# A change to a kernel

A Trainium2 kernel in Tile. Each change is traced through the code before it is run; then its result is given, and at the end why.

## The kernel

This version passes the check below. Parts that the changes do not touch are left out, as marked.

~~~python
from contextlib import ExitStack
import concourse.bass as bass
import concourse.tile as tile
from concourse import mybir
from concourse._compat import with_exitstack
from concourse.masks import make_identity
F32 = mybir.dt.float32
BF16 = mybir.dt.bfloat16
F16 = mybir.dt.float16
I32 = mybir.dt.int32
AF = mybir.ActivationFunctionType
OP = mybir.AluOpType
AX = mybir.AxisListType
SP = mybir.EngineType.SP
UNCHECKED = dict(skip_runtime_bounds_check_because="made on the chip within its bounds")
P = 128
N = 256
NC = 2
D = 768
KD = D // P
NE = 4096
NREL = 3
# ... lines 23 to 46 left out
def graph_ffn_stack_kernel(ctx: ExitStack, tc: tile.TileContext, a: dict, out: bass.AP):
# ... lines 48 to 50 left out
    wpool = ctx.enter_context(tc.tile_pool(name="weights", bufs=4))
# ... lines 52 to 62 left out
    def acc2(name="acc"):
        return psacc.tile([P, 2, 512], F32, tag="acc", name=name)
    def st(shape, name, dtype=F32, bufs=2):
        return small.tile(shape, dtype, tag=name, name=name, bufs=bufs)
    def load_w(src, name):
        K, M = src.shape
        kc = K // P
        view = src.rearrange("(c p) n -> p c n", p=P)
        if kc * M <= KD * D:
            t = wpool.tile([P, kc, M], F32, tag="w", name=name)
            nc.sync.dma_start(t, view)
            return lambda k, lo, hi: t[:, k, lo:hi]
        if kc > KD:
            h = kc // 2
            ts = []
            for i in range(2):
                t = wpool.tile([P, h, M], F32, tag="w", name=f"{name}_{i}")
                nc.sync.dma_start(t, view[:, i * h:(i + 1) * h, :])
                ts.append(t)
            return lambda k, lo, hi: ts[k // h][:, k % h, lo:hi]
        h = M // 2
        ts = []
        for i in range(2):
            t = wpool.tile([P, kc, h], F32, tag="w", name=f"{name}_{i}")
            nc.sync.dma_start(t, view[:, :, i * h:(i + 1) * h])
            ts.append(t)
        return lambda k, lo, hi: ts[lo // h][:, k, lo - (lo // h) * h:hi - (lo // h) * h]
    pin = tc.keep_in_program_order
    def mm_t(ps, w, lo, xT, kcs, start=True, stop=True, fixed=False):
# ... lines 92 to 95 left out
    def mm_n(acc, w, xT, kcs, c, m, stop=True):
# ... lines 97 to 101 left out
    def halves(t):
        return t.rearrange("p (a n) -> p a n", a=2)
# ... lines 104 to 113 left out
        at = COL_AT[name] + i
# ... lines 115 to 157 left out
    def rank_mask(v, n, k, name):
# ... lines 159 to 161 left out
        own = v[:, :, :, None].to_broadcast([P, NC, n, n])
# ... lines 163 to 168 left out
        mask = st([P, NC, n], name)
        nc.vector.tensor_scalar(mask, rank, float(k), None, op0=OP.is_lt)
# ... lines 171 to 192 left out
    def attention(pool, qT, kT, v, ctxT):
# ... lines 194 to 228 left out
        ahead = [weigh(0), weigh(1)]
# ... lines 230 to 233 left out
    def gat(pool, xl, H, C, asrc, adst, cnt, neg, clamp, post):
        hc = H * C
        a2 = st([P, 2, NC, H], f"gat_a{H}")
        for w, row in enumerate((asrc, adst)):
            for c in range(NC):
                tmp = pool.tile([P, hc], F32, tag="gat_tmp", name="gat_tmp")
# ... lines 240 to 290 left out
    held = ctx.enter_context(tc.tile_pool(name="keep", bufs=1, space=bass.MemoryType.DRAM))
    kept = held.tile([P, NC, N], F32, name="kept")
    dram = rel_ctx.enter_context(tc.tile_pool(name="dram", bufs=2, space=bass.MemoryType.DRAM))
    with tc.tile_pool(name="g0", bufs=1) as g0, tc.tile_pool(name="g0t", bufs=2) as g0t, \
            tc.tile_pool(name="g0s", bufs=3) as g0s, tc.tile_pool(name="g0w", bufs=5) as g0w:
# ... lines 296 to 322 left out
        with tc.tile_pool(name="graph", bufs=1) as gp, tc.tile_pool(name="onehot", bufs=5) as oh:
# ... lines 324 to 334 left out
            accs = [acc2(f"cnt_acc{s}") for s in range(NC)]
            last = NE // P - 1
# ... lines 337 to 407 left out
        def q_terms(w, c, i):
# ... lines 409 to 415 left out
            def place(parts):
                for j in range(2):
                    b, r = c * 2 + j, slice(j * 64, (j + 1) * 64)
                    nc.sync.dma_start(ga[0:64, b, fs], parts[r, 0, :])
                    nc.sync.dma_start(ga[64:P, b, fs], parts[r, 1, :])
                    for u in range(2):
                        nc.sync.dma_start(gb[0:64, u, b, fs], parts[r, 2, :])
            split3(ps, "qg", place)
            yield
        def node_terms(w, hT, c, i):
# ... lines 426 to 432 left out
            def place(parts):
                rows = dram.tile([P, 3, 384], BF16, tag="rows", name="hg_rows")
                nc.sync.dma_start(rows, parts)
                j0 = 0
                if c == 0:
                    j0 = 1
                    for u in range(2):
                        for s in range(3):
                            nc.sync.dma_start(gb[64 + s * 16:80 + s * 16, u, 0, fs], parts[u * 16:(u + 1) * 16, s, :])
                v = rows.rearrange("(j u n) s d -> u s n j d", j=4, u=2)
                for u in range(2):
                    for s in range(3):
                        nc.sync.dma_start(gb[64 + s * 16:80 + s * 16, u, c * 4 + j0:(c + 1) * 4, fs], v[u, s][:, j0:, :])
# ... lines 446 to 467 left out
        def blend(hT, qiT, nT, qy, c):
            cs = slice(c * P, (c + 1) * P)
            als = []
            def take():
                for i in range(2):
                    als.append(g0s.tile([P, 576], F32, tag="stg", name="al")[:, :384])
                    pin(nc.scalar.copy(als[i], al_ps[c][i]))
            first, gap = (3, 9) if c == 0 else (2, 1)
            later(1, take)
            for t in range(3):
# ... lines 478 to 482 left out
                def turn_up(t=t, th=th, ks=ks, sg=sg):
                    tag = "sd" if c == 0 or t == 0 else "al"
                    sg.append(one_bank(tag, "ps_blend")[:, :256].rearrange("p (k n) -> p k n", k=2))
# ... lines 486 to 497 left out
                later(first + gap * t, turn_up)
                later(first + gap * t + (c == 0), weigh)
                later(first + gap * t + 2 * (c == 0), mix)
# ... lines 501 to 511 left out
        def run(*gens):
            for g in gens:
                for _ in g:
# ... lines 515 to 521 left out
        for layer in range(2):
# ... lines 523 to 536 left out
            wa = load_w(a["L0_gnn_WqAT"], "w_qa")
            wb = load_w(a["L0_gnn_WqBT"], "w_qb")
# ... lines 539 to 541 left out
            if layer == 0:
                ws = [load_w(a["L0_gnn_W_rel2"][r], "w_rel") for r in range(NREL)]
# ... lines 544 to 557 left out
            def form(b, f):
                fs = slice(f * P, (f + 1) * P)
                g = wtile("gate", (NPB, LQ))
                for u in range(2):
                    acc = acc2("gate_acc")
# ... lines 563 to 571 left out
            def total(b, f, g):
                pin(nc.vector.tensor_reduce(qiT[:, f, b * NPB:(b + 1) * NPB], g, AX.X, OP.add))
# ... lines 574 to 578 left out
            for n, (b, f) in enumerate(units):
                q = qT[:, f, b * LQ:(b + 1) * LQ]
                if n % 3 == 2:
                    at = (n // 3) % 4 * LQ
                    q_ps = qy[:, at:at + LQ]
                    pin(nc.scalar.copy(q_ps, q))
                g = form(b, f)
                if n % 3 != 2:
                    pin(nc.gpsimd.tensor_tensor(g, g, q[:, None, :].to_broadcast([P, NPB, LQ]), OP.mult))
                    waiting.append((b, f, g))
                    continue
                late, waiting = waiting, []
                if before is not None:
                    total(*before)
                total(*late[0])
                pin(nc.vector.tensor_tensor(g, g, q_ps[:, None, :].to_broadcast([P, NPB, LQ]), OP.mult))
                total(b, f, g)
                before = late[1]
            total(*before)
            for _ in beside:
                steps[0] += 1
                flush()
            hT, more = nT, []
            if layer == 0:
                w_root = load_w(a["L0_gnn_W_root2"], "w_root")
                w_ga = load_w(a["L0_gnn_WgAT"], "w_ga")
                zs = [wtile("z", (NC, D)) for _ in range(NREL)]
                more = [(r, c, i) for c in range(NC) for r in range(NREL) for i in range(2)]
# ... lines 607 to 610 left out
            while pending or more:
                steps[0] += 1
                flush()
                if more:
                    r, c, i = more.pop(0)
# ... lines 616 to 620 left out
    rows = ctx.enter_context(tc.tile_pool(name="rows", bufs=6))
# ... lines 622 to 627 left out
    def row(name):
        src = a[name]
        t = rows.tile([P, 1024], F32, tag="row", name="row")[:, :src.shape[0]]
        nc.gpsimd.dma_start(t, src.partition_broadcast(P))
        return t
    with tc.tile_pool(name="f0", bufs=4) as f0, tc.tile_pool(name="f0t", bufs=5) as f0t, \
            tc.tile_pool(name="f0a", bufs=3) as f0a:
# ... lines 635 to 644 left out
        before = f0a.tile([P, NC, N], F32, name="before", bufs=1)
        for c in range(NC):
            bi = f0a.tile([P, N], I32, name="before_i", bufs=2)
# ... lines 648 to 653 left out
        at = SMALL_AT["L0_ffn_br"]
        nc.scalar.activation(sc, ps, AF.Sigmoid, bias=smalls[:, at:at + 1])
        own = f0a.tile([P, NC], F32, name="own", bufs=1)
        mask = f0a.tile([P, NC], F32, name="mask", bufs=1)
        keep = f0a.tile([P, NC], F32, name="keep", bufs=1)
        wcol = f0a.tile([P, NC], F32, name="wcol", bufs=1)
        for c in range(NC):
# ... lines 661 to 663 left out
            nc.vector.tensor_reduce(own[:, c:c + 1], t1[:, :P], AX.X, OP.add)
            nc.vector.tensor_scalar(t1, sc, own[:, c:c + 1], None, op0=OP.is_lt)
            nc.vector.scalar_tensor_tensor(t2, sc, own[:, c:c + 1], before[:, c, :], op0=OP.is_equal, op1=OP.mult)
            nc.vector.tensor_tensor(t1, t1, t2, OP.add)
            nc.vector.tensor_reduce(mask[:, c:c + 1], t1, AX.X, OP.add)
        top = float(max(1, int(round(0.15 * N))))
        nc.vector.tensor_scalar(keep, mask, top, None, op0=OP.is_ge)
        nc.vector.tensor_scalar(mask, mask, top, None, op0=OP.is_lt)
        tot = st([P, 1], "sc_tot")
        nc.vector.tensor_reduce(tot, sc, AX.X, OP.add)
        nc.vector.tensor_scalar(tot, tot, 1e-6, None, op0=OP.add)
        nc.vector.reciprocal(tot, tot)
        nc.vector.tensor_scalar(wcol, own, tot, None, op0=OP.mult)
# ... lines 677 to 684 left out
        for dst, wn in ((aT, "L0_ffn_Wq"), (kT, "L0_ffn_Wk")):
            w = load_w(a[wn], "w_qk")
# ... lines 687 to 694 left out
        w = load_w(a["L0_ffn_Wv"], "w_v")
        bv = row("L0_ffn_bv")
        for c in range(NC):
            acc = acc2("v_acc")
            mm_n(acc, w, nT, KD, c, D)
            nc.vector.tensor_tensor(halves(v[:, c, :]), acc[:, :, :384], halves(bv), OP.add)
# ... lines 701 to 706 left out
        w = load_w(a["L0_ffn_Wo"], "w_o")
        bo = row("L0_ffn_bo")
        for c in range(NC):
            acc = acc2("o_acc")
            mm_n(acc, w, cT, KD, c, D)
            nc.vector.tensor_tensor(halves(ao[:, c, :]), acc[:, :, :384], halves(bo), OP.add)
            nc.vector.tensor_scalar(ao[:, c, :], ao[:, c, :], mask[:, c:c + 1], None, op0=OP.mult)
            nc.vector.tensor_tensor(ao[:, c, :], ao[:, c, :], hs[:, c, :], OP.add)
        w = load_w(a["L0_ffn_Wm"], "w_m")
        bm = row("L0_ffn_bm")
        for c in range(NC):
            acc = acc2("m_acc")
            mm_n(acc, w, mT, KD, c, D)
            nc.vector.tensor_tensor(halves(hh[:, c, :]), acc[:, :, :384], halves(bm), OP.add)
# ... lines 721 to 726 left out
        w = load_w(a["L0_ffn_W1"], "w_f1")
# ... lines 728 to 732 left out
        w = load_w(a["L0_ffn_W2"], "w_f2")
        bf2 = row("L0_ffn_bf2")
        for c in range(NC):
            nc.vector.tensor_tensor(hh[:, c, :], hh[:, c, :], bf2, OP.add)
            nc.vector.tensor_tensor(x[:, c, :], x[:, c, :], hh[:, c, :], OP.add)
            acc = acc2("f2_acc")
            mm_n(acc, w, fT, 3, c, D)
            nc.vector.tensor_tensor(halves(x[:, c, :]), acc[:, :, :384], halves(x[:, c, :]), OP.add)
    def place(pool, mask, room):
        pos = bank("ps_pos")
        for c in range(NC):
            for q in range(c + 1):
                pin(nc.tensor.matmul(pos[:, c * 8:(c + 1) * 8], upper if q == c else ones, mask[:, q, :],
                                     start=q == 0, stop=q == c))
        for q in range(NC):
            pin(nc.tensor.matmul(pos[:, 16:24], ones, mask[:, q, :], start=q == 0, stop=q == NC - 1))
        at = pool.tile([P, NC, 8], F32, name="slot_at")
        nc.vector.scalar_tensor_tensor(at.rearrange("p c e -> p (c e)"), mask.rearrange("p c e -> p (c e)"), -1024.0,
                                       pos[:, :16], op0=OP.mult, op1=OP.add)
        hot = room.bitcast(BF16).rearrange("p (c e n) -> p c e n", c=NC, e=8)
        for e in range(8):
            for c in range(NC):
# ... lines 755 to 761 stand in the diff
            for c in range(NC):
                pin(nc.tensor.matmul(ps[:, e:e + 1], hot[:, c, e, h * P:(h + 1) * P], token[:, c:c + 1],
                                     start=c == 0, stop=c == NC - 1))
        return ps[:, :8]
    def dispatch(pool, cw, mask, hot, known):
        def tmp(shape, name, dtype=F32):
            return pool.tile(shape, dtype, name=name)
        pos, total = known[:, :16], known[:, 16:24]
        second = tmp([P, 8], "slots_second")
        nc.vector.tensor_copy(second, find(hot, 1))
        gt = tmp([P, 8, 8], "most_gt")
        eq = tmp([P, 8, 8], "most_eq")
        other = total[:, None, :].to_broadcast([P, 8, 8])
        own = total[:, :, None].to_broadcast([P, 8, 8])
        nc.vector.tensor_tensor(gt, other, own, OP.is_gt)
        nc.vector.tensor_tensor(eq, other, own, OP.is_equal)
        nc.vector.tensor_tensor(eq, eq, tri, OP.mult)
        nc.vector.tensor_tensor(gt, gt, eq, OP.add)
        rank = tmp([P, 8], "most_rank")
        nc.vector.tensor_reduce(rank, gt, AX.X, OP.add)
        is_j = tmp([P, 3, 8], "most_is")
        for j in range(3):
            nc.vector.tensor_scalar(is_j[:, j, :], rank, float(j), None, op0=OP.is_equal)
        both = tmp([P, 2, 3, 8], "most_both")
        nc.vector.tensor_tensor(both[:, 0], is_j, by_128[:, None, :].to_broadcast([P, 3, 8]), OP.mult)
# ... lines 787 to 801 stand in the diff
        for c in range(NC):
            nc.vector.tensor_scalar(v[:, c, :], pos[:, c * 8:(c + 1) * 8], float(P), None, op0=OP.is_ge)
            nc.vector.scalar_tensor_tensor(v[:, c, :], jump, 7.0 * P, v[:, c, :], op0=OP.add, op1=OP.mult)
            nc.vector.tensor_tensor(v[:, c, :], v[:, c, :], by_128, OP.add)
            nc.vector.tensor_tensor(v[:, c, :], pos[:, c * 8:(c + 1) * 8], v[:, c, :], OP.add)
        lo, hi = tmp([P, NC, 8], "row_lo"), tmp([P, NC, 8], "row_hi")
        flat = [t.rearrange("p c e -> p (c e)") for t in (v, mask, lo, hi)]
        nc.vector.scalar_tensor_tensor(flat[2], flat[1], -8192.0, flat[0], op0=OP.mult, op1=OP.add)
        nc.vector.scalar_tensor_tensor(flat[3], flat[1], 8192.0, flat[0], op0=OP.mult, op1=OP.add)
        ends = tmp([P, NC, 2], "row_ends")
        nc.vector.tensor_reduce(ends[:, :, 0], lo, AX.X, OP.min)
        nc.vector.tensor_reduce(ends[:, :, 1], hi, AX.X, OP.max)
        rows = tmp([P, NC, 2], "rows", I32)
        nc.vector.tensor_scalar(rows[:, :, 0], ends[:, :, 0], 8192.0, None, op0=OP.add)
        nc.vector.tensor_scalar(rows[:, :, 1], ends[:, :, 1], -8192.0, None, op0=OP.add)
        weights = tmp([P, NC, 2], "row_w")
        for i, t in enumerate((lo, hi)):
            nc.vector.tensor_tensor(t, t, ends[:, :, i, None].to_broadcast([P, NC, 8]), OP.is_equal)
            nc.vector.tensor_tensor(t, t, cw, OP.mult)
            nc.vector.tensor_reduce(weights[:, :, i], t, AX.X, OP.add)
# ... lines 822 to 828 stand in the diff
                pin(nc.tensor.matmul(acc[:, i, :384], gT[:, k, c * P:(c + 1) * P], w(k, i * 384, (i + 1) * 384),
                                     start=k == 0, stop=False))
            pin(nc.tensor.matmul(acc[:, i, :384], cwT[:, c * P:(c + 1) * P], b[:, i * 384:(i + 1) * 384],
                                 start=False, stop=True))
    def take_rows(dst, table, index):
        nc.gpsimd.indirect_dma_start(dst, None, table, bass.IndirectOffsetOnAxis(index, 0))
    def tile_t(pool, xg, name):
        t = pool.tile([P, KD, P], F32, name=name)
        for k in range(0, KD, 3):
            ps = bank("ps_xg")[:, :384].rearrange("p (k n) -> p k n", k=3)
            for j in range(3):
                pin(nc.tensor.transpose(ps[:, j, :], xg[:, (k + j) * P:(k + j + 1) * P], ident))
            nc.scalar.copy(t[:, k:k + 3, :], ps)
        return t
    def down_tile(gT, w, y):
        for i in range(2):
# ... lines 845 to 847 left out
            nc.scalar.copy(y[:, i * 384:(i + 1) * 384], ps)
    def add_rows(gathered, ys, rows, weights):
        table = ys.rearrange("e p d -> (e p) d")
        for c in range(NC):
            for j in range(2):
                y = gathered("yg")
                take_rows(y, table, rows[:, c, j:j + 1])
                nc.vector.scalar_tensor_tensor(x[:, c, :], y, weights[:, c, j:j + 1], x[:, c, :], op0=OP.mult, op1=OP.add)
    moe = ctx.enter_context(tc.tile_pool(name="moe", bufs=1))
    sel = moe.tile([72, 8, P], BF16, name="sel")
    nc.vector.memset(sel, 0.0)
    for g in range(3):
        r = slice(g * 32, g * 32 + 8)
        nc.vector.tensor_copy(sel[r], ident[r, g * 32:g * 32 + 8, None].to_broadcast([8, 8, P]))
    def bias_rows(name, n, w):
        out = moe.tile([72, w, n * P], BF16, name=f"{name}_rows")
        with tc.tile_pool(name="biases", bufs=1) as bp:
# ... lines 865 to 867 left out
            turned = bp.tile([m, P], F32, name="b_turned")
            nc.vector.tensor_copy(turned, ps[:m, :P])
            stored = held.tile([m, P], F32, name=f"{name}_stored")
            nc.gpsimd.dma_start(stored, turned)
# ... lines 872 to 887 left out
    def pick_bias(pool, is_j, j):
        of_e = pool.tile([P, D], F32, tag="y", name="sel_e").bitcast(BF16)[:72, :8 * P].rearrange("p (e s) -> p e s", e=8)
        nc.vector.tensor_tensor(of_e, sel, is_j[:72, j, :, None].to_broadcast([72, 8, P]), OP.mult)
        t = pool.tile([72, P], BF16, name="sel_j", bufs=1)
        with nc.allow_low_precision("sums of one 1 and seven 0"):
            nc.vector.tensor_reduce(t, of_e.rearrange("p e s -> p s e"), AX.X, OP.add)
        return t
    def turned(pool, g):
        gT = pool.tile([P, 3, P], F32, name="g_turned")
        ps = bank("ps_g")[:, :384].rearrange("p (k n) -> p k n", k=3)
        for k in range(3):
            pin(nc.tensor.transpose(ps[:, k, :], g[:, k * P:(k + 1) * P], ident))
        nc.scalar.copy(gT, ps)
        return gT
    def finish(pool, to, gT, w2):
        y = pool.tile([P, D], F32, tag="y", name="y")
        down_tile(gT, w2, y)
        nc.scalar.dma_start(to, y)
    def load_down(pool, src, bufs):
# ... lines 907 to 914 stand in the diff
    count_up = moe.tile([P, N], F16, name="count_up")
    token = moe.tile([P, NC], BF16, name="token")
    by_128 = moe.tile([P, 8], F32, name="by_128")
    with tc.tile_pool(name="count", bufs=1) as cp:
        up_i = cp.tile([P, N], I32, name="up_i")
        nc.gpsimd.iota(up_i, pattern=[[1, N]], base=-1024, channel_multiplier=0)
        nc.vector.tensor_copy(count_up, up_i)
        tok_i = cp.tile([P, NC], I32, name="tok_i")
        nc.gpsimd.iota(tok_i, pattern=[[P, NC]], base=0, channel_multiplier=1)
        nc.vector.tensor_copy(token, tok_i)
        by_i = cp.tile([P, 8], I32, name="by_i")
        nc.gpsimd.iota(by_i, pattern=[[P, 8]], base=0, channel_multiplier=0)
        nc.vector.tensor_copy(by_128, by_i)
        at_i = cp.tile([P, P], I32, name="at_i")
        nc.gpsimd.iota(at_i, pattern=[[1, P]], base=0, channel_multiplier=-1)
        nc.vector.tensor_scalar(upper, at_i, 0.0, None, op0=OP.is_gt)
# ... lines 931 to 935 left out
    with tc.tile_pool(name="g1", bufs=1) as g1, tc.tile_pool(name="g1a", bufs=2) as g1a:
# ... lines 937 to 941 left out
        w = load_w(a["L1_gnn_W1"], "w_g1")
        xl = g1.tile([P, NC, hc], F32, name="xl1")
        for c in range(NC):
            acc = acc2("xl_acc")
            mm_n(acc, w, h0T, KD, c, hc)
            nc.scalar.copy(halves(xl[:, c, :]), acc)
# ... lines 948 to 954 left out
        w = load_w(a["L1_gnn_Wr1"], "w_r1")
        br1 = row("L1_gnn_br1")
        for c in range(NC):
            nc.vector.scalar_tensor_tensor(h1[:, c, :], h1[:, c, :], 0.0, br1, op0=OP.max, op1=OP.add)
            acc = acc2("r1_acc")
            mm_n(acc, w, h0T, KD, c, hc)
            nc.vector.tensor_tensor(halves(h1[:, c, :]), acc, halves(h1[:, c, :]), OP.add)
        h1T = g1.tile([P, 8, N], F32, name="h1T")
        to_t(h1, h1T, 8)
        w = load_w(a["L1_gnn_W2"], "w_g2")
        xl2 = g1.tile([P, NC, D], F32, name="xl2")
        for c in range(NC):
            acc = acc2("xl2_acc")
            mm_n(acc, w, h1T, 8, c, D)
            nc.scalar.copy(halves(xl2[:, c, :]), acc[:, :, :384])
        h2 = g1.tile([P, NC, D], F32, name="h2")
        asrc, adst, b2 = row("L1_gnn_a_src2"), row("L1_gnn_a_dst2"), row("L1_gnn_b2")
        def post(d, acc, rs):
            scaled(h2[:, d, :], acc, rs, 1, D)
            nc.vector.tensor_tensor(h2[:, d, :], h2[:, d, :], b2, OP.add)
        gat(g1a, xl2, 1, D, asrc, adst, cnt1, neg1, OP.add, post)
        layernorm(h2, h2, D, row("L1_gnn_g2"), row("L1_gnn_be2"))
        w = load_w(a["L1_gnn_Wr2"], "w_r2")
        br2 = row("L1_gnn_br2")
        for c in range(NC):
            nc.vector.tensor_tensor(h2[:, c, :], h2[:, c, :], br2, OP.add)
            nc.vector.tensor_tensor(x[:, c, :], x[:, c, :], h2[:, c, :], OP.add)
# ... lines 982 to 990 stand in the diff
        ps = bank("ps_cw")
        for c in range(NC):
            nc.tensor.transpose(ps[:8, c * P:(c + 1) * P], cw[:, c, :], ident)
        nc.vector.tensor_copy(cwT[:8, :], ps[:8, :N])
        return cwT
    def down(accs, gT, w, first):
        for c in range(NC):
            for i in range(2):
                for k in range(3):
                    nc.tensor.matmul(accs[c][:, i, :384], gT[:, k, c * P:(c + 1) * P],
                                     w(k, i * 384, (i + 1) * 384), start=first and k == 0, stop=False)
    def down_bias(accs, cwT, b):
        for c in range(NC):
            for i in range(2):
                nc.tensor.matmul(accs[c][:, i, :384], cwT[:, c * P:(c + 1) * P], b[:, i * 384:(i + 1) * 384],
                                 start=False, stop=True)
    with tc.tile_pool(name="f1", bufs=1) as f1, tc.tile_pool(name="f1a", bufs=2) as f1a:
        def wide(name):
            return f1.tile([P, 2048], F32, tag="wide", name=name)
        xn = wide("xn2")[:, :NC * D].rearrange("p (c d) -> p c d", c=NC)
# ... lines 1011 to 1013 left out
        xT = f1.tile([P, KD, N], F32, name="xT2")
        to_t(xn, xT, KD)
        bo = f1.tile([8, D], F32, name="bo1")
        nc.gpsimd.dma_start(bo, a["L1_ffn_bo"])
        cw = router(xT, a["L1_ffn_WrT"])
        mask = rank_mask(cw, 8, 2, "mask8")
        own = f1.tile([P, NC, 8], F32, name="mask_own")
        nc.vector.memset(own, 0.0)
        nc.vector.tensor_copy(own[:, :, 1:], mask[:, :, 1:])
        w0 = load_w(a["L1_ffn_WiT"][0], "w_i")
        g0T = f1.tile([P, 3, N], F32, name="g0T")
        def up_first(o):
            ps = bank("ps_i")[:, :N]
# ... lines 1027 to 1033 stand in the diff
        up_first(1)
        up_first(2)
        slots = f1.tile([P, 8], I32, name="slots1")
        nc.vector.tensor_copy(slots, find(hot, 0))
        ps = bank("ps_row")[:, :N]
        for c in range(NC):
            pin(nc.tensor.matmul(ps[:, c * P:(c + 1) * P], cw[:, c, 0:1].to_broadcast([P, P]), ident, start=True, stop=True))
        wrow = f1.tile([P, N], F32, name="wrow1")
# ... lines 1042 to 1048 stand in the diff
        zero = gathered("zero")
# ... lines 1050 to 1068 stand in the diff
                pin(nc.tensor.matmul(ps, pick, bi[:, 0, :], start=False, stop=True))
                g = f1a.tile([P, 384], F32, name="g1")
                nc.scalar.activation(g, ps, AF.Gelu)
# ... lines 1072 to 1099 stand in the diff
        xn = g2.tile([P, NC, D], F32, tag="n", name="xn3")
        layernorm(x, xn, D)
        xT = g2.tile([P, 8, N], F32, tag="t", name="xT3")[:, :KD, :]
        to_t(xn, xT, KD)
        w = load_w(a["L2_gnn_W1T"], "w_g3")
        xl = g2.tile([P, NC, hc], F32, tag="l", name="xl3")
        for c in range(NC):
            acc = acc2("xl3_acc")
            mm_n(acc, w, xT, KD, c, hc)
            nc.scalar.copy(halves(xl[:, c, :]), acc)
# ... lines 1110 to 1118 left out
        w = load_w(a["L2_gnn_W2T"], "w_g4")
        xl2 = g2.tile([P, NC, D], F32, tag="n", name="xl4")
        for c in range(NC):
            acc = acc2("xl4_acc")
            mm_n(acc, w, h1T, 8, c, D)
            nc.scalar.copy(halves(xl2[:, c, :]), acc[:, :, :384])
        h2 = g2.tile([P, NC, hc], F32, tag="l", name="h4")[:, :, :D]
        asrc, adst, b2 = row("L2_gnn_att_src2"), row("L2_gnn_att_dst2"), row("L2_gnn_b2")
        def post(d, acc, rs):
            scaled(h2[:, d, :], acc, rs, 1, D)
            nc.vector.tensor_tensor(h2[:, d, :], h2[:, d, :], b2, OP.add)
            nc.vector.tensor_tensor(x[:, d, :], x[:, d, :], h2[:, d, :], OP.add)
        gat(g2a, xl2, 1, D, asrc, adst, cnt, neg, OP.add, post)
    with tc.tile_pool(name="f2", bufs=1) as f2, tc.tile_pool(name="f2a", bufs=2) as f2a:
        def wide(name):
            return f2.tile([P, 2048], F32, tag="wide", name=name)
        xn = wide("xn4")[:, :NC * D].rearrange("p (c d) -> p c d", c=NC)
# ... lines 1136 to 1138 left out
        xT = f2.tile([P, KD, N], F32, name="xT4")
        to_t(xn, xT, KD)
        b2 = f2.tile([9, D], F32, name="b2")
        nc.gpsimd.dma_start(b2[0:8, :], a["L2_ffn_B2"])
        nc.gpsimd.dma_start(b2[8:9, :], a["L2_ffn_Bs2"].partition_broadcast(1))
        cw = router(xT, a["L2_ffn_gate_wT"])
        def load_up(srcs):
            return [load_w(s, f"w_e{i}") for i, s in enumerate(srcs)]
        def up(o, w1, w3, xT, n, b1, b3, gT):
# ... lines 1148 to 1151 left out
            h = f2a.tile([P, 2, 384], F32, tag="h2", name="hsw")[:, :, :n]
# ... lines 1153 to 1159 left out
            sgm = f2a.tile([P, 384], F32, tag="sgm2", name="sgm")[:, :n]
# ... lines 1161 to 1164 left out
        gs = f2.tile([P, 3, N], F32, name="gs")
        def up_shared(o):
            up(o, *ws, xT, N, lambda i: col("L2_ffn_Bs1", i), lambda i: col("L2_ffn_Bs3", i), gs)
        softmax8(cw)
        normalize8(cw)
        at = SMALL_AT["L2_ffn_gate_b"]
        s8 = st([P, NC, 8], "s8")
        nc.vector.tensor_tensor(s8, cw, smalls[:, None, at:at + 8].to_broadcast([P, NC, 8]), OP.add)
        sg = st([P, NC, 4], "sg")
        nc.vector.tensor_reduce(sg, s8.rearrange("p c (g j) -> p c g j", g=4), AX.X, OP.add)
        gm = rank_mask(sg, 4, 2, "mask4")
        gneg = st([P, NC, 4], "gneg")
        nc.vector.tensor_scalar(gneg, gm, 1.0, BIG, op0=OP.subtract, op1=OP.mult)
        s4 = s8.rearrange("p c (g j) -> p (c g) j", g=4)
        for t, op in ((gm, OP.mult), (gneg, OP.add)):
# ... lines 1180 to 1191 stand in the diff
        ys = held.tile([11, P, D], F32, name="ys2")
        zero = gathered("zero")
        nc.vector.memset(zero, 0.0)
        for j in range(1, 3):
            nc.gpsimd.dma_start(ys[8 + j], zero)
        def fetch(e, index):
            xg = gathered("xg")
            take_rows(xg, table, index)
            w13 = load_up([a["L2_ffn_W1"][e], a["L2_ffn_W3"][e]])
            return xg, w13, load_down(f2a, a["L2_ffn_W2"][e], 2)
        def up_tile(ps, xgT, w, i, own, n):
# ... lines 1203 to 1211 stand in the diff
                (_, (w1, w3), w2), own, now = ahead, biases(), xgT
                if n + 1 < len(jobs):
                    ahead = jobs[n + 1][0]()
                acc = acc2("up1_acc")
# ... lines 1216 to 1222 stand in the diff
                    xgT = tile_t(f2a, ahead[0], "xgT")
                acc = acc2("up3_acc")
                up_tile(acc[:, 0, :384], now, w3, 0, own, 1)
                nc.vector.tensor_tensor(h[:, 0, :], acc[:, 0, :384], h[:, 0, :], OP.mult)
                nc.vector.tensor_scalar(h[:, 0, :], h[:, 0, :], 7.0, None, op0=OP.min)
                sgm = f2a.tile([P, 384], F32, tag="sgm2", name="sgm2")
                nc.scalar.activation(sgm, h[:, 0, :], AF.Sigmoid, scale=1.702)
                if last is not None:
                    finish(f2a, last[0], gT, last[2])
                up_tile(acc[:, 1, :384], now, w3, 1, own, 1)
                nc.vector.tensor_tensor(h[:, 1, :], acc[:, 1, :384], h[:, 1, :], OP.mult)
                nc.vector.tensor_scalar(h[:, 1, :], h[:, 1, :], 7.0, -7.0, op0=OP.min, op1=OP.max)
                nc.vector.scalar_tensor_tensor(h[:, 1, :], h[:, 1, :], 1.0, h[:, 0, :], op0=OP.add, op1=OP.mult)
                nc.vector.tensor_tensor(sgm, h[:, 1, :], sgm, OP.mult)
# ... lines 1237 to 1254 stand in the diff
        xn = g3.tile([P, NC, D], F32, tag="n", name="xn5")
        layernorm(x, xn, D)
        xT = g3.tile([P, KD, N], F32, name="xT5")
        to_t(xn, xT, KD)
        bd = g3.tile([P, 2, P], F32, name="bd")
        nc.vector.memset(bd, 0.0)
        for i, n in enumerate(("L3_gnn_WT", "L3_gnn_WresT")):
# ... lines 1262 to 1265 left out
        for i, dst in enumerate((ft, res)):
            for c in range(NC):
                acc = acc2("ft_acc")
# ... lines 1269 to 1271 left out
                nc.scalar.copy(halves(dst[:, c, :]), acc[:, :, :384])
# ... lines 1273 to 1278 left out
    with tc.tile_pool(name="f3", bufs=1) as f3, tc.tile_pool(name="f3a", bufs=3) as f3a:
# ... lines 1280 to 1283 left out
        wa = load_w(a["L3_ffn_AT"], "w_a")
        bl = f3.tile([P, 3 * D], F32, name="bl")
        nc.sync.dma_start(bl, a["L3_ffn_BT"])
        cw = router(xT, a["L3_ffn_W_gateT"])
        at = SMALL_AT["L3_ffn_b_gate"]
        nc.vector.tensor_tensor(cw, cw, smalls[:, None, at:at + 8].to_broadcast([P, NC, 8]), OP.add)
        softmax8(cw)
        normalize8(cw)
        mask = rank_mask(cw, 8, 2, "mask8")
        nc.vector.scalar_tensor_tensor(cw.rearrange("p c e -> p (c e)"), cw.rearrange("p c e -> p (c e)"), 2.0,
                                       mask.rearrange("p c e -> p (c e)"), op0=OP.mult, op1=OP.mult)
# ... lines 1295 to 1299 left out
        for c in range(NC):
            nc.vector.tensor_tensor(ad[:, c, :].rearrange("p (e r) -> p e r", e=8),
                                    ps[:, c, :].rearrange("p (e r) -> p e r", e=8),
                                    cw[:, c, :, None].to_broadcast([P, 8, 16]), OP.mult)
# ... lines 1304 to 1307 left out
        nc.scalar.copy(adT, ps)
        aT = f3.tile([P, KD, N], F32, name="aT6")
        kT = f3.tile([P, KD, N], F32, name="kT6")
        for i, dst in enumerate((aT, kT)):
            w = load_w(a["L3_ffn_W_qkvT"][:, i * D:(i + 1) * D], "w_qk3")
            for o in range(KD):
                ps = bank("ps_qk3")[:, :N]
                mm_t(ps, w, o * P, xT, KD, stop=False)
                lo = i * D + o * P
                nc.tensor.matmul(ps, bl[:, lo:lo + P], adT, start=False, stop=True)
# ... lines 1318 to 1322 left out
        w = load_w(a["L3_ffn_W_qkvT"][:, 2 * D:], "w_v3")
        bv = row("L3_ffn_bv")
        for c in range(NC):
            acc = acc2("v3_acc")
            for i in range(2):
# ... lines 1328 to 1330 left out
                lo = 2 * D + i * 384
                nc.tensor.matmul(acc[:, i, :384], adT[:, c * P:(c + 1) * P], bl[:, lo:lo + 384], start=False, stop=True)
            nc.vector.tensor_tensor(halves(v[:, c, :]), acc[:, :, :384], halves(bv), OP.add)
        cT = f3.tile([P, KD, N], F32, name="cT6")
        attention(f3a, aT, kT, v, cT)
        w = load_w(a["L3_ffn_W_projT"], "w_p")
        bp = row("L3_ffn_b_proj")
        for c in range(NC):
            nc.vector.tensor_tensor(x[:, c, :], x[:, c, :], bp, OP.add)
            acc = acc2("p_acc")
            mm_n(acc, w, cT, KD, c, D)
            nc.vector.tensor_tensor(halves(x[:, c, :]), acc[:, :, :384], halves(x[:, c, :]), OP.add)
            nc.sync.dma_start(out[c * P:(c + 1) * P, :], x[:, c, :])
def _laid_out(inputs):
    import numpy as np
    i = {k: np.asarray(v) for k, v in inputs.items()}
    def split(w, axis):
        return np.concatenate([np.take(w, range(0, w.shape[axis], 2), axis), np.take(w, range(1, w.shape[axis], 2), axis)], axis)
    a = {}
    for n in ("x", "src", "dst", "edge_type_3", "L0_gnn_W_rel1", "L0_gnn_W_root1", "L0_gnn_W_rel2", "L0_gnn_W_root2",
# ... lines 1351 to 1354 left out
              "L2_ffn_W2", "L2_ffn_B2", "L2_ffn_Ws2", "L2_ffn_Bs2", "L3_ffn_b_proj"):
# ... lines 1356 to 1364 left out
    a["L1_ffn_WiT"] = i["L1_ffn_Wi"].transpose(0, 2, 1)
    a["L1_ffn_WoT"] = i["L1_ffn_Wo"].transpose(0, 2, 1)
# ... lines 1367 to 1384 left out
    a["cols"] = np.concatenate([as_col[n].reshape(-1, P).T for n, _ in COLS], 1)
    a["smalls"] = np.concatenate([i[n].reshape(-1) for n, _ in SMALL])
# ... lines 1387 to 1400 left out
~~~

## The check

Each version is built for the chip and then run in the instruction-level simulator with its race detector on. The run must end, and the outputs must be finite and agree with the reference within bounds. A version can fail by a data race, a semaphore race, a deadlock, NaN or inf, wrong values, a read of memory that it has not written, or a refusal by the build. The simulator fills memory that was never written with NaN and refuses most reads of bytes that still belong to an earlier tile. Tile gives a tile its slot at its first write; tiles of one tag take their slots in the order in which the code first writes them, while other ready work may be reordered; a deadlock over slots is found when the kernel is built.

## Change 1, to the kernel above

~~~diff
--- before.py
+++ after.py
@@ -755,7 +755,13 @@
                 nc.vector.tensor_scalar(hot[:, c, e, :], count_up, at[:, c, e:e + 1], None, op0=OP.is_equal)
         known = pool.tile([P, 24], F32, name="slot_known")
         nc.vector.tensor_copy(known, pos[:, :24])
-        return hot, known
+        many = pool.tile([P, 8], F32, name="many")
+        nc.vector.tensor_scalar(many, known[:, 16:24], float(P), None, op0=OP.is_gt)
+        many_n = pool.tile([P, 1], F32, name="many_n")
+        nc.vector.tensor_reduce(many_n, many, AX.X, OP.add)
+        over = pool.tile([P, 1], I32, name="over")
+        nc.vector.tensor_copy(over, many_n)
+        return hot, known, over
     def find(hot, h):
         ps = bank("ps_slot")
         for e in range(8):
@@ -787,15 +793,10 @@
         nc.vector.tensor_tensor(both[:, 1], is_j, second[:, None, :].to_broadcast([P, 3, 8]), OP.mult)
         found = tmp([P, 2, 3], "most_found")
         nc.vector.tensor_reduce(found, both, AX.X, OP.add)
-        over = tmp([P, 4], "over", I32)
-        nc.vector.tensor_scalar(over[:, 1:4], found[:, 0, :], 1.0 / P, None, op0=OP.mult)
+        most = tmp([P, 3], "most", I32)
+        nc.vector.tensor_scalar(most, found[:, 0, :], 1.0 / P, None, op0=OP.mult)
         picks = tmp([P, 3], "picks", I32)
         nc.vector.tensor_copy(picks, found[:, 1, :])
-        many = tmp([P, 8], "many")
-        nc.vector.tensor_scalar(many, total, float(P), None, op0=OP.is_gt)
-        many_n = tmp([P, 1], "many_n")
-        nc.vector.tensor_reduce(many_n, many, AX.X, OP.add)
-        nc.vector.tensor_copy(over[:, 0:1], many_n)
         jump = tmp([P, 8], "row_jump")
         nc.vector.scalar_tensor_tensor(jump, rank, float(P), by_128, op0=OP.mult, op1=OP.subtract)
         v = tmp([P, NC, 8], "row_v")
@@ -822,7 +823,7 @@
         two = tmp([P, NC], "row_two")
         nc.vector.scalar_tensor_tensor(two, ends[:, :, 1], -16384.0, ends[:, :, 0], op0=OP.add, op1=OP.is_gt)
         nc.vector.tensor_tensor(weights[:, :, 1], weights[:, :, 1], two, OP.mult)
-        return rows, weights, over, picks, is_j
+        return rows, weights, most, picks, is_j
     def down_t(acc, gT, w, c, cwT, b):
         for i in range(2):
             for k in range(3):
@@ -907,8 +908,8 @@
         t = pool.tile([P, 3, D], F32, name="w_down", bufs=bufs)
         nc.sync.dma_start(t, src.rearrange("(c p) n -> p c n", p=P))
         return lambda k, lo, hi: t[:, k, lo:hi]
-    def nth(over, j):
-        return nc.values_load(over[0:1, 1 + j:2 + j], [SP], min_val=0, max_val=7, **UNCHECKED)
+    def nth(most, j):
+        return nc.values_load(most[0:1, j:j + 1], [SP], min_val=0, max_val=7, **UNCHECKED)
     upper = moe.tile([P, P], F32, name="upper")
     ones = moe.tile([P, P], F32, name="ones")
     nc.vector.memset(ones, 1.0)
@@ -982,9 +983,8 @@
             acc = acc2("r2_acc")
             mm_n(acc, w, h1T, 8, c, D)
             nc.vector.tensor_tensor(halves(x[:, c, :]), acc[:, :, :384], halves(x[:, c, :]), OP.add)
-    def add_acc(accs, *chunks):
-        for c in chunks or range(NC):
-            nc.vector.tensor_tensor(halves(x[:, c, :]), accs[c][:, :, :384], halves(x[:, c, :]), OP.add)
+    def add_acc(acc, c):
+        nc.vector.tensor_tensor(halves(x[:, c, :]), acc[:, :, :384], halves(x[:, c, :]), OP.add)
     def weights_t(pool, cw, n, name):
         cwT = pool.tile([n, N], F32, name=name)
         nc.vector.memset(cwT, 1.0)
@@ -1027,7 +1027,7 @@
             mm_t(ps, w0, o * P, xT, KD, fixed=True)
             nc.scalar.activation(g0T[:, o, :], ps, AF.Gelu, bias=col("L1_ffn_bi", o))
         up_first(0)
-        hot, known = place(f1, own, wide("hot"))
+        hot, known, over = place(f1, own, wide("hot"))
         softmax8(cw)
         nc.vector.tensor_tensor(cw, cw, mask, OP.mult)
         normalize8(cw)
@@ -1042,7 +1042,7 @@
         nc.scalar.copy(wrow, ps)
         nc.vector.tensor_tensor(g0T, g0T, wrow[:, None, :].to_broadcast([P, 3, N]), OP.mult)
         cwT = weights_t(f1, cw, 8, "cwT1")
-        rows1, w1s, over, picks, is_j = dispatch(f1, cw, own, hot, known)
+        rows1, w1s, most, picks, is_j = dispatch(f1, cw, own, hot, known)
         def gathered(name):
             return f1a.tile([P, D], F32, tag="rows", name=name, bufs=4)
         ys = held.tile([11, P, D], F32, name="ys1")
@@ -1050,19 +1050,25 @@
         nc.vector.memset(zero, 0.0)
         for j in (0, 8, 9, 10):
             nc.gpsimd.dma_start(ys[j], zero)
-        def fetch(e, index):
+        def take(index):
             xg = gathered("xg")
             take_rows(xg, table, index)
-            return xg, load_w(a["L1_ffn_WiT"][e], "w_i"), load_down(f1a, a["L1_ffn_WoT"][e], 3)
-        def tiles(jobs, between):
-            ahead = jobs[0][0]()
-            between()
-            xgT = tile_t(f1a, ahead[0], "xgT")
+            return xg
+        def load(e):
+            return load_w(a["L1_ffn_WiT"][e], "w_i"), load_down(f1a, a["L1_ffn_WoT"][e], 3)
+        def load_both(e):
+            t = wpool.tile([P, 2, KD * 384], F32, tag="w", name="w_io")
+            wi, wo = t[:, 0].rearrange("p (c n) -> p c n", c=KD), t[:, 1].rearrange("p (c n) -> p c n", c=3)
+            nc.sync.dma_start(wi, a["L1_ffn_WiT"][e].rearrange("(c p) n -> p c n", p=P))
+            nc.sync.dma_start(wo, a["L1_ffn_WoT"][e].rearrange("(c p) n -> p c n", p=P))
+            return lambda k, lo, hi: wi[:, k, lo:hi], lambda k, lo, hi: wo[:, k, lo:hi]
+        def tiles(jobs):
+            xgT = tile_t(f1a, jobs[0][0](), "xgT")
             last = None
-            for n, (_, biases, to) in enumerate(jobs):
-                (_, wi, wo), pick, now = ahead, biases(), xgT
+            for n, (_, weights, pick, to) in enumerate(jobs):
+                (wi, wo), pick, now = weights(), pick(), xgT
                 if n + 1 < len(jobs):
-                    ahead = jobs[n + 1][0]()
+                    xg = jobs[n + 1][0]()
                 ps = acc2("up_acc")[:, 0, :384]
                 for k in range(KD):
                     pin(nc.tensor.matmul(ps, now[:, k, :], wi(k, 0, 384), start=k == 0, stop=False))
@@ -1072,28 +1078,29 @@
                 if last is not None:
                     gT = turned(f1a, last[1])
                 if n + 1 < len(jobs):
-                    xgT = tile_t(f1a, ahead[0], "xgT")
+                    xgT = tile_t(f1a, xg, "xgT")
                 if last is not None:
                     finish(f1a, last[0], gT, last[2])
                 last = to, g, wo
-            return last
-        jobs = [(lambda e=e: fetch(e, slots[:, e:e + 1]), lambda e=e: sel[:, e, :], ys[e]) for e in range(1, 8)]
-        more = [(lambda j=j: fetch(nth(over, j), picks[:, j:j + 1]), lambda j=j: pick_bias(f1a, is_j, j), ys[8 + j])
-                for j in range(3)]
+            to, g, wo = last
+            finish(f1a, to, turned(f1a, g), wo)
         wo0 = load_down(f1a, a["L1_ffn_WoT"][0], 3)
-        accs = [acc2("moe_acc0")]
-        def between():
-            down_t(accs[0], g0T, wo0, 0, cwT, bo)
-            add_acc(accs, 0)
-        to, g, wo = tiles(jobs, between)
-        accs.append(acc2("moe_acc1"))
-        down_t(accs[1], g0T, wo0, 1, cwT, bo)
-        add_acc(accs, 1)
-        finish(f1a, to, turned(f1a, g), wo)
+        ahead = [load(1)]
         count = nc.values_load(over[0:1, 0:1], min_val=0, max_val=3, **UNCHECKED)
         with tc.If(count > 0, preferred_fallthrough_block=False):
-            to, g, wo = tiles(more, lambda: None)
-            finish(f1a, to, turned(f1a, g), wo)
+            tiles([(lambda j=j: take(picks[:, j:j + 1]), lambda j=j: load_both(nth(most, j)),
+                    lambda j=j: pick_bias(f1a, is_j, j), ys[8 + j]) for j in range(3)])
+        jobs = [(lambda e=e: take(slots[:, e:e + 1]), lambda e=e: ahead.pop() if e == 1 else load(e),
+                 lambda e=e: sel[:, e, :], ys[e]) for e in range(1, 8)]
+        first = jobs[0][0]()
+        jobs[0] = (lambda: first, *jobs[0][1:])
+        acc = acc2("moe_acc0")
+        down_t(acc, g0T, wo0, 0, cwT, bo)
+        add_acc(acc, 0)
+        tiles(jobs)
+        acc = acc2("moe_acc1")
+        down_t(acc, g0T, wo0, 1, cwT, bo)
+        add_acc(acc, 1)
         add_rows(gathered, ys, rows1, w1s)
     with tc.tile_pool(name="g2", bufs=1) as g2, tc.tile_pool(name="g2a", bufs=2) as g2a:
         hc = 1024
@@ -1180,12 +1187,12 @@
             nc.vector.tensor_tensor(s4, s4, t.rearrange("p c g -> p (c g)")[:, :, None].to_broadcast([P, NC * 4, 2]), op)
         mask = rank_mask(s8, 8, 2, "mask8")
         up_shared(0)
-        hot, known = place(f2, mask, wide("hot"))
+        hot, known, over = place(f2, mask, wide("hot"))
         up_shared(1)
         nc.vector.tensor_tensor(cw, cw, mask, OP.mult)
         slots = f2.tile([P, 8], I32, name="slots2")
         nc.vector.tensor_copy(slots, find(hot, 0))
-        rows2, w2s, over, picks, is_j = dispatch(f2, cw, mask, hot, known)
+        rows2, w2s, most, picks, is_j = dispatch(f2, cw, mask, hot, known)
         cwT = weights_t(f2, cw, 9, "cwT2")
         def gathered(name):
             return f2a.tile([P, D], F32, tag="rows", name=name, bufs=4)
@@ -1203,9 +1210,7 @@
             for k in range(KD):
                 pin(nc.tensor.matmul(ps, xgT[:, k, :], w(k, i * 384, (i + 1) * 384), start=k == 0, stop=False))
             pin(nc.tensor.matmul(ps, own, b13[:, n, i * 384:(i + 1) * 384], start=False, stop=True))
-        def tiles(jobs, between):
-            ahead = jobs[0][0]()
-            between()
+        def tiles(jobs, ahead):
             xgT = tile_t(f2a, ahead[0], "xgT")
             last = None
             for n, (_, biases, to) in enumerate(jobs):
@@ -1216,7 +1221,7 @@
                 h = f2a.tile([P, 2, 384], F32, tag="h2", name="h2")
                 for i in range(2):
                     up_tile(acc[:, i, :384], now, w1, i, own, 0)
-                    nc.scalar.copy(h[:, i, :], acc[:, i, :384])
+                nc.scalar.copy(h, acc[:, :, :384])
                 if last is not None:
                     gT = turned(f2a, last[1])
                 if n + 1 < len(jobs):
@@ -1237,18 +1242,20 @@
                 last = to, sgm, w2
             return last
         jobs = [(lambda e=e: fetch(e, slots[:, e:e + 1]), lambda e=e: sel[:, e, :], ys[e]) for e in range(8)]
-        more = [(lambda j=j: fetch(nth(over, j), picks[:, j:j + 1]), lambda j=j: pick_bias(f2a, is_j, j), ys[8 + j]) for j in range(3)]
-        to, g, w2 = tiles(jobs + more[:1], lambda: up_shared(2))
-        ws2 = load_down(f2a, a["L2_ffn_Ws2"], 2)
-        accs = [acc2(f"moe2_acc{c}") for c in range(NC)]
-        down_t(accs[0], gs, ws2, 0, cwT, b2)
-        add_acc(accs, 0)
+        more = [(lambda j=j: fetch(nth(most, j), picks[:, j:j + 1]), lambda j=j: pick_bias(f2a, is_j, j), ys[8 + j]) for j in range(3)]
+        ahead = jobs[0][0]()
+        up_shared(2)
+        ws2 = []
+        jobs.append((more[0][0], lambda: (ws2.append(load_down(f2a, a["L2_ffn_Ws2"], 2)), more[0][1]())[1], more[0][2]))
+        to, g, w2 = tiles(jobs, ahead)
         finish(f2a, to, turned(f2a, g), w2)
-        down_t(accs[1], gs, ws2, 1, cwT, b2)
-        add_acc(accs, 1)
+        for c in range(NC):
+            acc = acc2(f"moe2_acc{c}")
+            down_t(acc, gs, ws2[0], c, cwT, b2)
+            add_acc(acc, c)
         count = nc.values_load(over[0:1, 0:1], min_val=0, max_val=3, **UNCHECKED)
         with tc.If(count > 1, preferred_fallthrough_block=False):
-            to, g, w2 = tiles(more[1:], lambda: None)
+            to, g, w2 = tiles(more[1:], more[1][0]())
             finish(f2a, to, turned(f2a, g), w2)
         add_rows(gathered, ys, rows2, w2s)
     with tc.tile_pool(name="g3", bufs=1) as g3, tc.tile_pool(name="g3a", bufs=2) as g3a:
~~~

### Trace

1. The hunks, in order.
- `place`: new `many` [P,8], `many_n` [P,1] and `over` [P,1] I32 in the caller's pool; returns three values.
- `dispatch`: `over` [P,4] becomes `most` [P,3]; the `many` code goes; the return is renamed.
- `nth`: reads column j of `most` instead of 1+j of `over`.
- `add_acc`: takes one accumulator and one chunk.
- L1: `fetch` splits into `take`, `load` and `load_both` (tag "w", [P,2,2304]); `tiles` takes 4-tuples and finishes its own last job; the `If` moves ahead of the seven ordinary jobs; `moe_acc0` comes before them and `moe_acc1` after.
- L2: `tiles(jobs, ahead)`; one ScalarE copy over two banks; `ws2` loads inside job 8's bias lambda; accumulation follows the last finish.

2. `place`. `known` is written by `tensor_copy(known, pos[:, :24])`, then `many` reads `known[:, 16:24]`. `dispatch` formerly used `total = known[:, 16:24]`, the same bytes. `over` is converted from F32 by `tensor_copy(over, many_n)`, written before `values_load(over[0:1, 0:1]...)`. Both callers now unpack three values. All operands are SBUF on VectorE, and the F32 reduction needs no low-precision permission. Values are unchanged.

3. `most`. The write is `tensor_scalar(most, found[:, 0, :], 1.0 / P...)`, shape [P,3] from [P,3]. `nth` reads `most[0:1, j:j + 1]` for j = 0, 1, 2, all inside the tile. Expert ids 0..7 result, as from `over[:, 1:4]`. Space changes by one small padded tile per pool; no total can be formed from the printed lines.

4. `load_both` shapes. The slot is 2·2304·4 = 18432 bytes, equal to KD·D·4 = 18432, so tag "w" does not grow. `wi` is 2304/6 = 384 columns against WiT[e] (768,384); `wo` is 2304/3 = 768 columns against WoT[e] (384,768). The halves are disjoint and together fill the tile. The register comes from `values_load(..., [SP])`, and both DMAs are `nc.sync`, the engine holding it. The expert index is right for both matrices since `nth` is called once.

5. Can tag "w" starve in L1? There are four slots. `w0` is last read by `up_first(2)`, before the `If`. `load(1)` holds one slot across the `If`. Inside, job 0 takes a second, job 1 a third, job 2 a fourth. Job 0's last reader is its `finish` in iteration 1, before job 2's load in iteration 2. At most three in-block tiles plus `load(1)` fit even with no release. After the block `ahead.pop()` uses `load(1)`; load(2) starts in iteration 1 and finds a released slot.

6. Can `w_down` (3 buffers) starve? `wo0` lives until `moe_acc1`, after all seven jobs. `load(1)` takes the second slot, load(2) the third. Does load(3) wait for `wo0`? That would be a cycle if slots went strictly round. The earlier version also kept `wo0` until after its `tiles(jobs)` while loading seven more, so slots are given from those free. Iteration 2 (e=3) asks after `finish` of e=1 in iteration 1, whose matmuls precede it. Held: `wo0`, e=2, e=3. Iteration 6 holds `wo0`, e=6, e=7. Demand is lower than before, when e=3 was fetched ahead of e=1's finish. The `If` does not touch `w_down`.

7. L1 loop by hand. In the `If`: `xgT` from job 0's take; iteration 0 takes rows 1, multiplies, sets `last`; iteration 1 loads, takes rows 2, turns job 0's g, transposes rows 2, finishes job 0; iteration 2 takes nothing and finishes job 1; after the loop `finish(f1a, to, turned(f1a, g), wo)` closes job 2. "rows" has four buffers: `zero` has only DMA readers, and at most two gathers live. `sel_j` has one buffer; job j's matmul reads it before job j+1's reduction writes it, and Tile adds that wait.

8. Names. `(wi, wo), pick, now = weights(), pick(), xgT` evaluates the right side first, so rebinding `pick` is harmless. `jobs[0] = (lambda: first, *jobs[0][1:])` stays a 4-tuple; `first` is gathered once. L2 rebinds `ahead`, but every L1 lambda has been called by then.

9. Ordering around the moved `If`. It reads `picks`, `is_j` and `most`, all written by `dispatch` above it. It reads `table` and `bi`, whose definitions are left out; the earlier `tiles` used them in this region too. It writes `ys[8 + j]` through ScalarE's queue after `nc.gpsimd.dma_start(ys[j], zero)`. The Trainium skill's DMA page says that two DMAs are not ordered by a queue and need the completion semaphore. Both name the tile `ys`, so Tile records the write-after-write and puts the wait there. `add_rows` reads afterwards under the same tile. If skipped, the zeros remain, and no token points at those rows when no expert exceeds 128.

10. L1 accumulation. `moe_acc0` opens with `start=k == 0` per bank and closes with `stop=True` before being read. Each `moe_acc` has its own tile, so no group's start clears another's bits. x[:,0] and x[:,1] each receive one sum; `add_rows` follows.

11. L2 `tiles`. `ahead` is job 0's fetch, then `up_shared(2)`, matching the former order. In the `If`, `tiles(more[1:], more[1][0]())` evaluates the fetch inside the block; two jobs run, j=1 and j=2, and `finish` closes the second.

12. `ws2` with two `w_down` buffers. At iteration 8, job 7's and job 8's weights are held when `load_down(Ws2)` is issued. Does it block job 7's finish? The DMA waits on SP; job 7's `finish` needs `gT`, its own `w2`, PE and ScalarE, and job 8's own loads precede `ws2` on SP. No SP work is needed between. Job 7's finish frees the slot, then `ws2` lands; `down_t` reads `ws2[0]` later. The tuple's `[1]` hands `pick_bias` back as `own`. In the `If`, both slots can be released.

13. `nc.scalar.copy(h, acc[:, :, :384])`: [P,2,384] both sides, bank stride 512. The skill's advanced-details page allows one instruction to read several PSUM banks, and existing copies such as that into `xl2` have this form. It follows both `up_tile` calls in the text and waits for both halves, so `h` is complete before the products.

14. Weighing. Arithmetic is the same apart from when sums enter x. The riskiest new access is `ws2` in a two-slot tag while job 8 runs, closed by `finish(f2a, last[0], gT, last[2])` in iteration 8; next is `load(1)` held across the `If`, closed by the four-slot count. What remains is unseen space and builder treatment of tiles that live across an `If`. The forecast is a pass.

Verdict before the run: it passes the check (chance of passing: 86 in 100).

### Result

The version passed the check. It also gave the right result on a Trainium2 chip.

## Why change 1 passed

A near version deadlocked:

~~~text
DeadlockException: Deadlock detected!
Tile row_6693 (needed by I-6694, InstDMACopy from kernel.py::631) is waiting for a slot of tag 'row' (without tag= or offset=, a tile's tag is its name) of pool 'rows' (bufs=6); all of that tag's slots are held by row_5013, row_5015, row_5017, row_5244, row_5246, row_5248.
Tile w_down_4434 (needed by I-4424, BassTileConditionalBlock from kernel.py::1086) is waiting for a slot of tag 'w_down' (without tag= or offset=, a tile's tag is its name) of pool 'f1a' (bufs=3); only 2 of that tag's slots are held (by w_down_4397, w_down_4405), but this control-flow block can't start until as many are free as its body uses.
[cut]
~~~

From that version to this one (the hunks that bear on the fault; 7 others are left out):

~~~diff
--- before.py
+++ after.py
@@ -1050,15 +1051,23 @@
         for j in (0, 8, 9, 10):
             nc.gpsimd.dma_start(ys[j], zero)
-        def fetch(e, index):
+        def take(index):
             xg = gathered("xg")
             take_rows(xg, table, index)
-            return xg, load_w(a["L1_ffn_WiT"][e], "w_i"), load_down(f1a, a["L1_ffn_WoT"][e], 3)
-        def tiles(jobs, ahead):
-            xgT = tile_t(f1a, ahead[0], "xgT")
+            return xg
+        def load(e):
+            return load_w(a["L1_ffn_WiT"][e], "w_i"), load_down(f1a, a["L1_ffn_WoT"][e], 3)
+        def load_both(e):
+            t = wpool.tile([P, 2, KD * 384], F32, tag="w", name="w_io")
+            wi, wo = t[:, 0].rearrange("p (c n) -> p c n", c=KD), t[:, 1].rearrange("p (c n) -> p c n", c=3)
+            nc.sync.dma_start(wi, a["L1_ffn_WiT"][e].rearrange("(c p) n -> p c n", p=P))
+            nc.sync.dma_start(wo, a["L1_ffn_WoT"][e].rearrange("(c p) n -> p c n", p=P))
+            return lambda k, lo, hi: wi[:, k, lo:hi], lambda k, lo, hi: wo[:, k, lo:hi]
+        def tiles(jobs):
+            xgT = tile_t(f1a, jobs[0][0](), "xgT")
             last = None
-            for n, (_, biases, to) in enumerate(jobs):
-                (_, wi, wo), pick, now = ahead, biases(), xgT
+            for n, (_, weights, pick, to) in enumerate(jobs):
+                (wi, wo), pick, now = weights(), pick(), xgT
                 if n + 1 < len(jobs):
-                    ahead = jobs[n + 1][0]()
+                    xg = jobs[n + 1][0]()
                 ps = acc2("up_acc")[:, 0, :384]
                 for k in range(KD):
@@ -1070,23 +1079,24 @@
                     gT = turned(f1a, last[1])
                 if n + 1 < len(jobs):
-                    xgT = tile_t(f1a, ahead[0], "xgT")
+                    xgT = tile_t(f1a, xg, "xgT")
                 if last is not None:
                     finish(f1a, last[0], gT, last[2])
                 last = to, g, wo
-            return last
-        jobs = [(lambda e=e: fetch(e, slots[:, e:e + 1]), lambda e=e: sel[:, e, :], ys[e]) for e in range(1, 8)]
-        more = [(lambda j=j: fetch(nth(over, j), picks[:, j:j + 1]), lambda j=j: pick_bias(f1a, is_j, j), ys[8 + j])
-                for j in range(3)]
+            to, g, wo = last
+            finish(f1a, to, turned(f1a, g), wo)
         wo0 = load_down(f1a, a["L1_ffn_WoT"][0], 3)
-        ahead = jobs[0][0]()
+        ahead = [load(1)]
+        count = nc.values_load(over[0:1, 0:1], min_val=0, max_val=3, **UNCHECKED)
+        with tc.If(count > 0, preferred_fallthrough_block=False):
+            tiles([(lambda j=j: take(picks[:, j:j + 1]), lambda j=j: load_both(nth(most, j)),
+                    lambda j=j: pick_bias(f1a, is_j, j), ys[8 + j]) for j in range(3)])
+        jobs = [(lambda e=e: take(slots[:, e:e + 1]), lambda e=e: ahead.pop() if e == 1 else load(e),
+                 lambda e=e: sel[:, e, :], ys[e]) for e in range(1, 8)]
+        first = jobs[0][0]()
+        jobs[0] = (lambda: first, *jobs[0][1:])
         acc = acc2("moe_acc0")
         down_t(acc, g0T, wo0, 0, cwT, bo)
         add_acc(acc, 0)
-        count = nc.values_load(over[0:1, 0:1], min_val=0, max_val=3, **UNCHECKED)
-        with tc.If(count > 0, preferred_fallthrough_block=False):
-            to, g, wo = tiles(more, more[0][0]())
-            finish(f1a, to, turned(f1a, g), wo)
-        to, g, wo = tiles(jobs, ahead)
-        finish(f1a, to, turned(f1a, g), wo)
+        tiles(jobs)
         acc = acc2("moe_acc1")
         down_t(acc, g0T, wo0, 1, cwT, bo)
@@ -1233,19 +1243,19 @@
             return last
         jobs = [(lambda e=e: fetch(e, slots[:, e:e + 1]), lambda e=e: sel[:, e, :], ys[e]) for e in range(8)]
-        more = [(lambda j=j: fetch(nth(over, j), picks[:, j:j + 1]), lambda j=j: pick_bias(f2a, is_j, j), ys[8 + j]) for j in range(3)]
+        more = [(lambda j=j: fetch(nth(most, j), picks[:, j:j + 1]), lambda j=j: pick_bias(f2a, is_j, j), ys[8 + j]) for j in range(3)]
         ahead = jobs[0][0]()
         up_shared(2)
+        ws2 = []
+        jobs.append((more[0][0], lambda: (ws2.append(load_down(f2a, a["L2_ffn_Ws2"], 2)), more[0][1]())[1], more[0][2]))
+        to, g, w2 = tiles(jobs, ahead)
+        finish(f2a, to, turned(f2a, g), w2)
+        for c in range(NC):
+            acc = acc2(f"moe2_acc{c}")
+            down_t(acc, gs, ws2[0], c, cwT, b2)
+            add_acc(acc, c)
         count = nc.values_load(over[0:1, 0:1], min_val=0, max_val=3, **UNCHECKED)
         with tc.If(count > 1, preferred_fallthrough_block=False):
             to, g, w2 = tiles(more[1:], more[1][0]())
             finish(f2a, to, turned(f2a, g), w2)
-        ws2 = []
-        jobs.append((more[0][0], lambda: (ws2.append(load_down(f2a, a["L2_ffn_Ws2"], 2)), more[0][1]())[1], more[0][2]))
-        to, g, w2 = tiles(jobs, ahead)
-        finish(f2a, to, turned(f2a, g), w2)
-        for c in range(NC):
-            acc = acc2(f"moe2_acc{c}")
-            down_t(acc, gs, ws2[0], c, cwT, b2)
-            add_acc(acc, c)
         add_rows(gathered, ys, rows2, w2s)
     with tc.tile_pool(name="g3", bufs=1) as g3, tc.tile_pool(name="g3a", bufs=2) as g3a:
~~~

The easiest place to break is the L1 `tc.If`, which now stands while `wo0` and the weights of `load(1)` are still needed afterwards. The message gives the rule: a control-flow block "can't start until as many are free as its body uses".

In the near version `more` used `fetch`, whose `load_down(f1a, a["L1_ffn_WoT"][e], 3)` ran for three jobs inside the block. `w_down_4397` and `w_down_4405` (likely `wo0` and the down weights of `ahead`) held two of three slots, and both were released only by code after the block. One free slot was too few, so neither side could move.

Here `load_both` puts both matrices of an extra expert into one tile, `wpool.tile([P, 2, KD * 384], F32, tag="w", name="w_io")`, so the body takes no `w_down` slot. Tag "w" has four: `load(1)` keeps one and the three `w_io` tiles take three. `w0` ends with `up_first(2)`, before the block. In L2 the second `If` now follows `finish` and both `down_t` calls, so neither `ahead` nor `ws2` holds a slot across it. That the near version's L2 order would also have blocked is likely, not run. The row wait in the message is likely a consequence.

The trace in hindsight. The forecast was right. Step 5 decided it: "At most three in-block tiles plus `load(1)` fit even with no release" is 3 + 1 = 4 slots of "w". Step 6 adds that "The `If` does not touch `w_down`", which is what the near version lacked. The trace did not state that a block needs its slots free before it starts; its count happens to satisfy that rule. The pass settles the L2 load of `ws2` in a two-slot tag, the space left open in step 3, and the tiles that live across an `If`, left open in step 14. Step 9 rested on left-out definitions of `table` and `bi`.

To carry over. When a `tc.If` moves to where tiles loaded before it are read only after it, count per tag the slots held across the block plus those its body uses, against `bufs`, since slots held for code that cannot be reordered ahead of the block cannot be released to let it start.
